# A change to a kernel

A Trainium2 kernel in Tile. Each change is traced through the code before it is run; then its result is given, and at the end why.

## The inputs

From the reference program:

~~~python
kernel_name = 'mk_xattn_seq_d2_seqx_r4_39c4d2'
~~~

The reference program's inputs, by name, type and shape:

~~~text
x: float32 [16, 128, 512]
ctx_2048: float32 [16, 128, 512]
L0_xattn_ln1_w: float32 [512]
L0_xattn_ln1_b: float32 [512]
L0_xattn_ln2_w: float32 [512]
L0_xattn_ln2_b: float32 [512]
L0_xattn_maa_x: float32 [512]
L0_xattn_maa_w1: float32 [512, 160]
L0_xattn_maa_w2: float32 [5, 32, 512]
L0_xattn_maa_stack: float32 [1, 5, 512]
L0_xattn_time_decay: float32 [512]
L0_xattn_td_w1: float32 [512, 64]
L0_xattn_td_w2: float32 [64, 512]
L0_xattn_u: float32 [32, 16, 1]
L0_xattn_Wr: float32 [512, 512]
L0_xattn_Wk: float32 [512, 512]
L0_xattn_Wv: float32 [512, 512]
L0_xattn_Wg: float32 [512, 512]
L0_xattn_Wo: float32 [512, 512]
L0_xattn_gn_w: float32 [512]
L0_xattn_gn_b: float32 [512]
L0_xattn_ffn_maa_k: float32 [512]
L0_xattn_ffn_maa_r: float32 [512]
L0_xattn_Wfk: float32 [512, 512]
L0_xattn_Wfr: float32 [512, 512]
L0_xattn_Wfv: float32 [512, 512]
L1_xattn_Wn: float32 [128, 128]
L1_xattn_bn: float32 [128]
L1_xattn_Wm: float32 [128, 128]
L1_xattn_bm: float32 [128]
L1_xattn_Wl: float32 [128, 128]
L1_xattn_bl: float32 [128]
L1_xattn_Wo: float32 [128, 128]
L1_xattn_bo: float32 [128]
~~~

## The kernel

This version passes the check below.

~~~python
from contextlib import ExitStack, nullcontext
import concourse.bass as bass
import concourse.tile as tile
from concourse import mybir
from concourse._compat import with_exitstack
FP = mybir.dt.float32
FPR = mybir.dt.float32r
I32 = mybir.dt.int32
AF = mybir.ActivationFunctionType
ALU = mybir.AluOpType
AX = mybir.AxisListType
B, L, E, H, S = 16, 128, 512, 32, 16
EPS = 1e-5
(V_LN1W, V_LN1B, V_MAAX, V_TD, V_U, V_GNW, V_GNB, V_LN2W, V_LN2B, V_FMK, V_FMR) = range(11)
NV = 11
n = 2
G = B // n
NT = n * L
PRO = (1, 2, 4, 8, 16)
LEV = (4, 8, 16)
WOFF = {2: 0, 4: 64, 8: 96, 16: 112, 32: 120}
OFF = [0, 1, 2, 3, 4, 4]
ORDER = [3, 4, 2, 1, 0, 5]
DLY = [-0.2, 0.2, 0.0, 0.4, 0.8, 0.4]
EARLY = {0: [0, 1], 1: [2, 3], 2: [4, 5, 6, 7]}
LASTX = 2
@with_exitstack
def rwkv_xattn_kernel(ctx: ExitStack, tc: tile.TileContext, a: dict, out: bass.AP):
    nc = tc.nc
    const = ctx.enter_context(tc.tile_pool(name="const", bufs=1))
    small = ctx.enter_context(tc.tile_pool(name="small", bufs=4))
    ps = ctx.enter_context(tc.tile_pool(name="ps", bufs=1, space=bass.MemoryType.PSUM))
    dr = ctx.enter_context(tc.tile_pool(name="dr", bufs=2, space=bass.MemoryType.DRAM))
    sb = ctx.enter_context(tc.tile_pool(name="sb", bufs=2))
    sb1 = ctx.enter_context(tc.tile_pool(name="sb1", bufs=1))
    xpool = ctx.enter_context(tc.tile_pool(name="xp", bufs=2))
    PSB = dict(bx=2, c=2, lv=2, ls=1, la=1)
    def T(tag, g=None, last=None):
        if g == G - 1 and last:
            tag = last
        return dict(tag=tag, bufs=PSB[tag])
    def load(name, shape, dt=FP):
        t = const.tile(shape, dt, name=name)
        nc.sync.dma_start(out=t, in_=a[name])
        return t
    def loadx(g):
        x = xpool.tile([128, n, 512], FP, name="x")
        nc.sync.dma_start(out=x, in_=a["x"][n * g : n * g + n].rearrange("b t e -> t b e"))
        return [x[:, b] for b in range(n)]
    def loadxn(g):
        t = [sb.tile([128, 512], FP, name="xn") for _ in range(n)]
        for b in range(n):
            nc.sync.dma_start(out=t[b], in_=a["x"][n * g + b])
        return t
    x0 = loadxn(0)
    vec = load("vec", [128, NV, 4])
    ident = load("ident", [128, 128])
    st = load("st", [128, 2, 4, B])
    w1 = load("maa_w1", [128, 4, 160])
    LATE = dict(td_w1=[128, 4, 64], td_w2=[128, 512], l1w=[128, 4, 128], l1b=[128, 4], emat=[128, 32], bdm=[128, 8, 16],
                lvm=[128, 3, 16], dgm=[128, 32])
    late = {k: const.tile(v, I32 if k in ("lvm", "dgm") else FP, name=k) for k, v in LATE.items()}
    td1, td2, l1w, l1b, emat, bdm, lvm, dgm = late.values()
    WnT, WmT, Wl, WoT = (l1w[:, i, :] for i in range(4))
    wcT = const.tile([128, 128], FP, name="wcT")
    cb = const.tile([128, 1], FP, name="cb")
    def load_late():
        for k in late:
            nc.sync.dma_start(out=late[k], in_=a[k])
        nc.vector.tensor_scalar(vec[:, V_GNW : V_GNB + 1, :], vec[:, V_GNW : V_GNB + 1, :], 0.5, None, ALU.mult)
        pc = ps.tile([128, 512], FP, name="pc", **T("ls"))
        nc.tensor.matmul(pc[:, 0:128], lhsT=Wl, rhs=WoT, start=True, stop=True)
        nc.tensor.matmul(pc[:, 128:129], lhsT=WoT, rhs=l1b[:, 2:3], start=True, stop=True)
        nc.vector.tensor_copy(wcT, pc[:, 0:128])
        nc.vector.tensor_tensor(cb, pc[:, 128:129], l1b[:, 3:4], ALU.add)
    mhalf = const.tile([128, 1], FP, name="mhalf")
    nc.gpsimd.memset(mhalf, -0.5)
    halft = const.tile([128, 1], FP, name="halft")
    nc.gpsimd.memset(halft, 0.5)
    stk = [const.tile([98, 5, 256], FPR, name=f"sk{i}") for i in range(2)]
    KX = const.tile([128, 4 * n, 8, 64], FP, name="KX")
    VX = const.tile([128, 4, 4, 128], FP, name="VX")
    AM = const.tile([128, n, 32, 32], FP, name="AM")
    PP = const.tile([128, 4, 516], FP, name="PP")
    def clear():
        for sk in stk:
            nc.gpsimd.memset(sk[96:98].bitcast(FP), 1.0)
        nc.gpsimd.memset(PP.rearrange("p a f -> p (a f)"), 0.0)
        nc.gpsimd.memset(KX.rearrange("p a h s -> p (a h s)"), 0.0)
        nc.gpsimd.memset(VX.rearrange("p c q f -> p (c q f)"), 0.0)
        nc.gpsimd.memset(AM.rearrange("p b h s -> p (b h s)"), 0.0)
    D = {}
    def rownorm(dst, xap, tag, how, ssum=None):
        sm = lambda nm, w=1: small.tile([128, w], FP, name=nm, tag=tag + nm)
        rs, nb = sm("rs"), sm("nb")
        lin = lambda o, i, scale, bias: nc.vector.tensor_scalar(o, i, scale, bias, ALU.mult, ALU.add)
        if how == "dve":
            st6, mv = sm("st6", 6), sm("mv", 2)
            nc.vector.bn_stats(st6, xap)
            nc.vector.bn_aggr(mv, st6)
            lin(nb, mv[:, 0:1], -1.0, 0.0)
            lin(rs, mv[:, 1:2], 1.0, EPS)
        else:
            if ssum is None:
                ssum = sm("su")
                nc.scalar.activation(dst, xap, AF.Identity, accum_out=ssum)
            lin(nb, ssum, -1.0 / E, 0.0)
            sq = sm("sq")
            nc.scalar.activation(dst, xap, AF.Square, bias=nb, accum_out=sq)
            lin(rs, sq, 1.0 / E, EPS)
        D["pow"] = nc.gpsimd.tensor_tensor(rs, rs, mhalf[:, 0:1], ALU.pow).ins
        nc.vector.tensor_tensor(nb, nb, rs, ALU.mult)
        nc.scalar.activation(dst, xap, AF.Identity, bias=nb, scale=rs)
    def axpb(dst, x, vi, y):
        for cc in range(4):
            nc.vector.scalar_tensor_tensor(dst[:, cc], x[:, cc], vec[:, vi, cc : cc + 1], y[:, cc], ALU.mult, ALU.add)
    w2s = const.tile([98, 5, 512], FPR, name="w2s")
    def stack_w2():
        a2 = a["maa_w2"].rearrange("p f e -> p (f e)")
        ws = w2s.rearrange("p f e -> p (f e)")
        for i in range(3):
            c = slice(1024 * i, min(1024 * i + 1024, 2560))
            w2 = sb.tile([128, 1024], FP, name="w2", tag="wb")[:, 0 : c.stop - c.start]
            for r in range(3):
                nc.sync.dma_start(out=w2[32 * r : 32 * r + 32], in_=a2[:, c])
            nc.vector.tensor_copy(ws[0:96, c], w2[0:96])
            nc.vector.tensor_tensor(ws[32:64, c], w2[32:64], ws[32:64, c].bitcast(FP), ALU.subtract)
        ms = sb.tile([128, 1024], FP, name="ms", tag="wb")[0:5]
        nc.sync.dma_start(out=ms[:, 0:512], in_=a["maa_stack"].rearrange("p f e -> (p f) e"))
        msh = sb.tile([128, 512], FPR, name="msh", tag="wb")[0:5]
        nc.vector.tensor_copy(msh, ms[:, 0:512])
        msl = sb.tile([128, 512], FPR, name="msl", tag="wc")[0:5]
        nc.vector.tensor_tensor(msl, ms[:, 0:512], msh.bitcast(FP), ALU.subtract)
        msD = dr.tile([2, 5, 512], FP, name="msD", bufs=1)
        nc.sync.dma_start(out=msD[0], in_=msh.bitcast(FP))
        nc.sync.dma_start(out=msD[1], in_=msl.bitcast(FP))
        nc.sync.dma_start(out=w2s[96:98].bitcast(FP), in_=msD)
    wvc = dr.tile([2, 128, 2, 512], FP, name="wvc", bufs=1)
    def center_wv():
        for m2 in range(2):
            wvs = sb.tile([128, 2, 512], FP, name="wvs", tag="wb")
            nc.sync.dma_start(out=wvs, in_=a["Wv"][m2])
            wv = wvs.rearrange("p m (h j) -> p (m h) j", j=16)
            mj = small.tile([128, 64], FP, name="mj", bufs=1)
            nc.vector.tensor_reduce(mj, wv, AX.X, ALU.add)
            nc.vector.tensor_scalar(mj, mj, 1.0 / S, None, ALU.mult)
            nc.vector.tensor_tensor(wv, wv, mj[:, :, None].to_broadcast([128, 64, 16]), ALU.subtract)
            nc.sync.dma_start(out=wvc[m2], in_=wvs)
    JORD = [0, 3, 1, 2, 4]
    def norm_T(xs, sidx, vw, vb, g, xT, how, ssum):
        xn = []
        for b in range(n):
            t = xs[b] if how == "dve" else sb.tile([128, 512], FP, name="xn")
            rownorm(t, xs[b], "ln", how, ssum[b])
            xn.append(t)
        nc.gpsimd.tensor_copy(xT[:, :, :, 0], st[:, sidx, :, n * g : n * g + n])
        for c0 in range(0, 4, 2):
            pt = ps.tile([128, 2, n, 128], FP, name="pt", **T("c"))
            for c in range(2):
                for b in range(n):
                    nc.tensor.transpose(pt[:, c, b], xn[b][:, 128 * (c0 + c) : 128 * (c0 + c) + 128], ident)
            for c in range(2):
                cc = c0 + c
                nc.scalar.activation(xT[:, cc, :, 1:129], pt[:, c], AF.Identity,
                                     bias=vec[:, vb, cc : cc + 1], scale=vec[:, vw, cc : cc + 1])
    def wpair(nm, m2):
        late = nm in ("Wo", "Wfk", "Wfr", "Wfv")
        t = sb.tile([128, 2, 512], FP, name="wb", tag="wc" if late else "wb", bufs=2)
        nc.sync.dma_start(out=t, in_=wvc[m2] if nm == "Wv" else a[nm][m2])
        return t
    def proj(nm, xm, m2):
        pj = ps.tile([128, 2, NT], FP, name="pj", **T("bx"))
        wb = wpair(nm, m2).rearrange("p m (c f) -> p m c f", c=4)
        for m in range(2):
            for cc in range(4):
                nc.tensor.matmul(pj[:, m], lhsT=wb[:, m, cc, :], rhs=xm[:, cc], start=cc == 0, stop=cc == 3)
        return pj.rearrange("p c (b t) -> p c b t", b=n)
    def stageB(g):
        D.setdefault(g, {})
        yield
        x = x0 if g == 0 else loadxn(g)
        xaT = sb.tile([128, 4, n, 129], FP, name="xaT")
        norm_T(x, 1, V_LN1W, V_LN1B, g, xaT, "dve", (None, None))
        yield
        sx = sb.tile([128, 4, n, 128], FP, name="sx")
        nc.vector.tensor_tensor(sx, xaT[:, :, :, 0:128], xaT[:, :, :, 1:129], ALU.subtract)
        xq = sb1.tile([128, 4, n, 128], FP, name="xq", tag="gt")
        axpb(xq, sx, V_MAAX, xaT[:, :, :, 1:129])
        if g == 0:
            with tc.issue_after(D["pow"]):
                clear()
            stack_w2()
            load_late()
        p1 = ps.tile([128, 2, NT], FP, name="p1", **T("c"))
        for cc in range(4):
            nc.tensor.matmul(p1[:, 0], lhsT=w1[:, cc, 0:128], rhs=xq[:, cc], start=cc == 0, stop=cc == 3)
        for cc in range(4):
            for q in range(4):
                nc.tensor.matmul(p1[32 * q : 32 * q + 32, 1, 0:64], lhsT=w1[:, cc, 128:160],
                                 rhs=xq[:, cc, q // 2, 64 * (q % 2) : 64 * (q % 2) + 64], start=cc == 0, stop=cc == 3)
        hl = sb1.tile([128, 2, 2, NT], FPR, name="thhl", tag="gt")
        th = sb.tile([128, 2, NT], FP, name="th", tag="xn")
        for k, f in enumerate((NT, 64)):
            nc.scalar.activation(th[:, k, 0:f], p1[:, k, 0:f], AF.Tanh)
            nc.scalar.copy(hl[:, 0, k, 0:f], th[:, k, 0:f])
            nc.vector.tensor_tensor(hl[:, 1, k, 0:f], th[:, k, 0:f], hl[:, 0, k, 0:f].bitcast(FP), ALU.subtract)
        sk = stk[g % 2]
        for i, j in enumerate(JORD):
            for q in range(4 if j == 4 else 1):
                src, c = (slice(32 * q, 32 * q + 32), slice(64 * q, 64 * q + 64)) if j == 4 else (slice(32 * j, 32 * j + 32), slice(0, NT))
                o = slice(0, c.stop - c.start)
                nc.vector.tensor_copy(sk[0:32, j, c], hl[src, 0, j // 4, o])
                nc.scalar.copy(sk[32:64, j, c], hl[src, 0, j // 4, o])
                (nc.vector.tensor_copy if (i + q) % 2 else nc.scalar.copy)(sk[64:96, j, c], hl[src, 1, j // 4, o])
        D[g].update(xaT=xaT, sx=sx)
        if g == 0:
            center_wv()
        yield
    def stageB2(g):
        d = D[g]
        xaT, sx, sk = d["xaT"], d["sx"], stk[g % 2]
        mixed = {}
        def mix(j):
            t = mixed.pop(j) if j in mixed else mix_(j)
            i = JORD.index(j)
            if i < 4:
                mixed[JORD[i + 1]] = mix_(JORD[i + 1])
            return t
        def mix_(j):
            xm = sb.tile([128, 4, n, 128], FP, name="xm", tag="xm")
            for c2 in range(2):
                px = ps.tile([128, 2, NT], FP, name="px", **T("bx"))
                for c in range(2):
                    cc = 2 * c2 + c
                    nc.tensor.matmul(px[:, c], lhsT=w2s[:, j, 128 * cc : 128 * cc + 128], rhs=sk[:, j],
                                     start=True, stop=True)
                sl = slice(2 * c2, 2 * c2 + 2)
                nc.vector.tensor_tensor(xm[:, sl], px.rearrange("p c (b t) -> p c b t", b=n), sx[:, sl], ALU.mult)
                nc.vector.tensor_tensor(xm[:, sl], xm[:, sl], xaT[:, sl, :, 1:129], ALU.add)
            return xm
        def do_w():
            xm = mix(1)
            pd = ps.tile([128, L], FP, name="pd", **T("bx"))
            for cc in range(4):
                for b in range(n):
                    nc.tensor.matmul(pd[64 * b : 64 * b + 64], lhsT=td1[:, cc, :], rhs=xm[:, cc, b], start=cc == 0,
                                     stop=cc == 3)
            dt = sb1.tile([128, L], FP, name="dt")
            nc.scalar.activation(dt, pd, AF.Tanh)
            w = sb1.tile([128, 4, n, 128], FP, name="w")
            pw = [ps.tile([128, 4, L], FP, name="pw", **T("bx")) for _ in range(n)]
            for m in range(4):
                for b in range(n):
                    f = slice(64 * b, 64 * b + 64)
                    nc.tensor.matmul(pw[b][:, m], lhsT=td2[f, 128 * m : 128 * m + 128], rhs=dt[f], start=True, stop=True)
            for m in range(4):
                for b in range(n):
                    nc.scalar.activation(w[:, m, b], pw[b][:, m], AF.Exp, bias=vec[:, V_TD, m : m + 1])
            nc.scalar.activation(w, w, AF.Exp, scale=-1.0)
            d["w"] = w
        def chan(nm, j, name):
            xm = mix(j)
            t = sb.tile([128, 4, n, 128], FP, name=name)
            for m2 in range(2):
                nc.scalar.copy(t[:, 2 * m2 : 2 * m2 + 2], proj(nm, xm, m2))
            d[name] = t
        def do_v():
            xm = mix(2)
            wbs = [wpair("Wv", m2) for m2 in range(2)]
            vt = sb.tile([128, n, 512], FP, name="vt")
            for b in range(n):
                pv = ps.tile([128, 512], FP, name="pv", **T("bx"))
                for m in range(4):
                    nc.tensor.matmul(pv, lhsT=xm[:, m, b], rhs=wbs[m // 2][:, m % 2], start=m == 0, stop=m == 3)
                nc.scalar.copy(vt[:, b], pv)
            d["vt"] = vt
            vD = d["vD"] = dr.tile([128, n, 512], FP, name="vD")
            nc.sync.dma_start(out=vD, in_=vt)
        def do_g():
            xm = mix(4)
            gt = sb1.tile([128, 4, n, 128], FP, name="gt", tag="gt")
            for m2 in range(2):
                pj4 = proj("Wg", xm, m2)
                sl = slice(2 * m2, 2 * m2 + 2)
                nc.scalar.activation(gt[:, sl], pj4, AF.Tanh, scale=0.5)
                nc.vector.scalar_tensor_tensor(gt[:, sl], gt[:, sl], 1.0, pj4, ALU.add, ALU.mult)
            gD = dr.tile([128, 4, n, 128], FP, name="gD", bufs=4)
            d["last"] = nc.sync.dma_start(out=gD, in_=gt)
            d["gD"] = gD
        for j in JORD:
            (lambda: chan("Wk", 0, "k"), do_w, do_v, lambda: chan("Wr", 3, "r"), do_g)[j]()
            yield
    def stageR(g):
        d = D[g]
        k, r, w, vt = d["k"], d["r"], d["w"], d["vt"]
        wl = sb1.tile([128, 4 * n, 124], FP, name="wl")
        src = w.rearrange("p c b t -> p (c b) t")
        for m in PRO:
            v = src.rearrange("p a (k s) -> p a k s", s=2)
            dst = wl[:, :, WOFF[2 * m] : WOFF[2 * m] + 64 // m]
            nc.vector.tensor_tensor(dst, v[:, :, :, 0], v[:, :, :, 1], ALU.mult)
            src = dst
        kf, rf = (t.rearrange("p c b t -> p (c b) t") for t in (k, r))
        s0 = sb1.tile([128, n, 4, 16], FP, name="s0")
        nc.sync.dma_start(out=s0.rearrange("p b c j -> p (b c j)"), in_=a["s0"][g])
        sm = small.tile([128, n, 4], FP, name="sm")
        nc.vector.tensor_reduce(sm, s0, AX.X, ALU.add)
        nc.vector.tensor_scalar(sm, sm, 1.0 / S, None, ALU.mult)
        nc.vector.tensor_tensor(s0, s0, sm[:, :, :, None].to_broadcast([128, n, 4, 16]), ALU.subtract)
        dg = PP.rearrange("p a (s q) -> p a s q", s=4)
        four = lambda t, b, o, k: t[:, :, b].rearrange("p a (q s) -> p a s q", s=4)[:, :, o : o + k]
        ru = sb1.tile([128, 4, n, 128], FP, name="ru", tag="at")
        for cc in range(4):
            nc.scalar.activation(ru[:, cc], r[:, cc], AF.Identity, scale=vec[:, V_U, cc : cc + 1])
        def pairs(b):
            tt = lambda o, x, y: nc.vector.tensor_tensor(o, x, y, ALU.mult)
            tt(dg[:, :, :, 0:128:4], four(ru, b, 0, 4), four(k, b, 0, 4))
            tt(dg[:, :, 0:3, 1:129:4], four(r, b, 1, 3), four(k, b, 0, 3))
            kw = sb1.tile([128, 4, 2, 32], FP, name="kw")
            tt(kw, four(k, b, 0, 2), four(w, b, 1, 2))
            tt(dg[:, :, 0:2, 2:129:4], four(r, b, 2, 2), kw)
            tt(kw[:, :, 0], kw[:, :, 0], w[:, :, b, 2:128:4])
            tt(dg[:, :, 0, 3:129:4], r[:, :, b, 3:128:4], kw[:, :, 0])
            pq = ps.tile([128, 512], FP, name="pq", **T("lv"))
            for cc in range(4):
                nc.tensor.matmul(pq[32 * cc : 32 * cc + 32], lhsT=emat, rhs=PP[:, cc, 0:512], start=True, stop=True)
            pc = sb1.tile([128, 512], FP, name="pc4", tag="kt")
            nc.scalar.copy(pc, pq)
            p4 = ps.tile([128, 4, 4, 32], FP, name="p4", **T("lv"))
            for q in range(4):
                nc.tensor.transpose(p4[:, q].rearrange("p c h -> p (c h)"), pc[:, 128 * q : 128 * q + 128], ident)
            for cc in range(4):
                nc.vector.copy_predicated(
                    AM[:, b, 8 * cc : 8 * cc + 8].rearrange("p h (q s) -> p h q s", s=4),
                    dgm.rearrange("p (q s) -> p q s", s=4)[:, None].to_broadcast([128, 8, 8, 4]),
                    p4[:, :, cc, 0:8].rearrange("p s h -> p h s")[:, :, None].to_broadcast([128, 8, 8, 4]))
        def expand(li):
            m = LEV[li]
            ks = sb1.tile([128, 4 * n, 64], FP, name="ks", tag="sq")
            nc.scalar.copy(ks.rearrange("p a (q m) -> p a q m", m=m),
                           kf.rearrange("p a (q s m) -> p a q s m", s=2, m=m)[:, :, :, 0])
            for h in range(8):
                p = slice(16 * h, 16 * h + 16)
                nc.sync.dma_start(out=KX[p, :, h], in_=ks[p])
        def wblock(m, half):
            if m == 1:
                return w.rearrange("p c b (q s) -> p (c b) q s", s=2)[:, :, :, half : half + 1]
            v = wl[:, :, WOFF[m] : WOFF[m] + 128 // m].rearrange("p a (q s) -> p a q s", s=2)[:, :, :, half : half + 1]
            return v if m == 1 else v.to_broadcast([128, 4 * n, 64 // m, m])
        def decay(t, m, half):
            v = t.rearrange("p a (q s m) -> p a q s m", s=2, m=m)[:, :, :, half]
            nc.vector.tensor_tensor(v, v, wblock(m, 1 - half), ALU.mult)
        for b in range(n):
            pairs(b)
            yield
        decay(kf, 1, 0)
        decay(kf, 2, 0)
        expand(0)
        decay(kf, 4, 0)
        decay(rf, 1, 1)
        decay(rf, 2, 1)
        yield
        for li, m in enumerate(LEV):
            pl = []
            for b in range(n):
                t = ps.tile([128, 512], FP, name="pl", **T("lv"))
                pl.append(t)
                for cc in range(4):
                    for c in range(4):
                        cs = slice(32 * c, 32 * c + 32)
                        nc.tensor.matmul(t[cs, 128 * cc : 128 * cc + 128], lhsT=r[:, cc, b, cs],
                                         rhs=KX[:, n * cc + b, :, 16 * c : 16 * c + 16], start=True, stop=True)
            yield
            for b in range(n):
                nc.vector.copy_predicated(
                    AM[:, b].rearrange("p h (q s m) -> p h q s m", s=2, m=m)[:, :, :, 0],
                    lvm[:, li].rearrange("p (q m) -> p q m", m=m)[:, None].to_broadcast([128, 32, 16 // m, m]),
                    pl[b].rearrange("p (h q m) -> p h q m", h=32, m=m))
            decay(rf, m, 1)
            if li < 2:
                expand(li + 1)
                decay(kf, 2 * m, 0)
            yield
        y = sb1.tile([128, n, 512], FP, name="y")
        var = small.tile([128, n, 32], FP, name="var", bufs=2)
        for b in range(n):
            for q in range(4):
                nc.sync.dma_start(out=VX[32 * q : 32 * q + 32, :, q],
                                  in_=d["vD"][:, b, 128 * q : 128 * q + 128].rearrange("(c s) f -> s c f", s=32))
            pk = ps.tile([128, 512], FP, name="pk", **T("lv"))
            for cc in range(4):
                nc.tensor.transpose(pk[:, 128 * cc : 128 * cc + 128], k[:, cc, b], ident)
            kt = sb1.tile([128, 512], FP, name="kt")
            nc.scalar.copy(kt, pk)
            Sx = sb1.tile([128, 4, 4, 8, 16], FP, name="Sx")
            Sc = s0[:, b, :, None, :].to_broadcast([128, 4, 4, 16])
            def spread(c, src):
                o = Sx[:, c].rearrange("p m (a q) j -> p m a (q j)", a=2)
                nc.vector.tensor_tensor(o, src, bdm.rearrange("p (a q) j -> p a (q j)", a=2)[:, None].to_broadcast([128, 4, 2, 64]), ALU.mult)
            nc.vector.tensor_tensor(Sx[:, 0], s0[:, b, :, None, :].to_broadcast([128, 4, 8, 16]),
                                    bdm[:, None].to_broadcast([128, 4, 8, 16]), ALU.mult)
            vb = vt[:, b].rearrange("p (q x j) -> p x q j", q=4, x=8)
            yield
            pu = [ps.tile([128, 4, 4, 16], FP, name="pu", **T("lv")) for _ in range(2)]
            def gains(cs_):
                for cc in range(4):
                    for hf in range(2):
                        f = slice(64 * hf, 64 * hf + 64)
                        for c in cs_:
                            cs = slice(32 * c, 32 * c + 32)
                            nc.tensor.matmul(pu[c][f, cc], lhsT=kt[cs, 128 * cc + 64 * hf : 128 * cc + 64 * hf + 64],
                                             rhs=vb[cs, 2 * cc + hf], start=True, stop=True)
            gains((0, 1))
            yield
            for c in range(3):
                wc = wl.rearrange("p (c b) s -> p c b s", b=n)[:, :, b, WOFF[32] + c]
                Sn = sb.tile([128, 4, 4, 16], FP, name="Sn")
                nc.vector.tensor_tensor(Sn, Sc, wc[:, :, None, None].to_broadcast([128, 4, 4, 16]), ALU.mult)
                nc.vector.tensor_tensor(Sn, Sn, pu[c], ALU.add)
                if c == 0:
                    pu.append(ps.tile([128, 4, 4, 16], FP, name="pu", **T("lv")))
                    gains((2,))
                spread(c + 1, Sn.rearrange("p m q j -> p m (q j)")[:, :, None].to_broadcast([128, 4, 2, 64]))
                Sc = Sn
                yield
            at = sb1.tile([128, 8, 128], FP, name="at")
            for x4 in range(2):
                pa = ps.tile([128, 4, 128], FP, name="pa", **T("lv"))
                for x in range(4):
                    nc.tensor.transpose(pa[:, x], AM[:, b, 4 * (4 * x4 + x) : 4 * (4 * x4 + x) + 4].rearrange("p h s -> p (h s)"), ident)
                nc.scalar.copy(at[:, 4 * x4 : 4 * x4 + 4], pa)
            yield
            po = ps.tile([128, 512], FP, name="po", **T("lv"))
            for cc in range(4):
                for c in range(4):
                    cs = slice(32 * c, 32 * c + 32)
                    nc.tensor.matmul(po[cs, 128 * cc : 128 * cc + 128], lhsT=r[:, cc, b, cs],
                                     rhs=Sx[:, c, cc].rearrange("p h j -> p (h j)"), start=True, stop=True)
                for x in (2 * cc, 2 * cc + 1):
                    for c in range(4):
                        cs = slice(32 * c, 32 * c + 32)
                        nc.tensor.matmul(po[cs, 64 * x : 64 * x + 64], lhsT=at[:, x, cs],
                                         rhs=VX[:, c, :, 16 * x : 16 * x + 16], start=False, stop=True,
                                         skip_group_check=True)
            yield
            nc.scalar.copy(y[:, b], po)
            sq = sb1.tile([128, 512], FP, name="sq")
            nc.scalar.activation(sq, y[:, b], AF.Square)
            nc.vector.tensor_reduce(var[:, b], sq.rearrange("p (h j) -> p h j", j=16), AX.X, ALU.add)
            yield
        v, t, rs = (small.tile([128, n, 32], FP, name=q, bufs=2) for q in ("gv", "gt", "gr"))
        nc.vector.tensor_scalar(v, var, 1.0 / S, EPS, ALU.mult, ALU.add)
        nc.vector.tensor_scalar(t.bitcast(I32), v.bitcast(I32), 1, None, ALU.logical_shift_right)
        nc.vector.tensor_scalar(rs.bitcast(I32), t.bitcast(I32), -1, 0x5F3759DF, ALU.mult, ALU.add)
        for _ in range(4):
            nc.vector.tensor_tensor(t, rs, rs, ALU.mult)
            nc.vector.scalar_tensor_tensor(t, t, -0.5, v, ALU.mult, ALU.mult)
            nc.vector.scalar_tensor_tensor(rs, t, 1.5, rs, ALU.add, ALU.mult)
        y4 = y.rearrange("p b (h j) -> p (b h) j", j=16)
        nc.vector.tensor_tensor(y4, y4, rs.rearrange("p b h -> p (b h)")[:, :, None].to_broadcast([128, n * 32, 16]), ALU.mult)
        d["y"] = y
        yield
    def behind(g):
        return tc.issue_after(D[g]["last"].ins) if g < G else nullcontext()
    def stageC(g):
        d = D[g]
        with behind(g + 1):
            x = d["x"] = loadx(g)
            wo = [wpair("Wo", m2) for m2 in range(2)]
        d["ssum"] = [None, None]
        yT = sb1.tile([128, 4, n, 128], FP, name="yT")
        gt = sb1.tile([128, 4, n, 128], FP, name="gt2", tag="xk2")
        nc.sync.dma_start(out=gt, in_=d["gD"])
        for b in range(n):
            pt = ps.tile([128, 4, 128], FP, name="py", **T("c"))
            for m in range(4):
                nc.tensor.transpose(pt[:, m], d["y"][:, b, 128 * m : 128 * m + 128], ident)
            for m in range(4):
                nc.scalar.activation(yT[:, m, b], pt[:, m], AF.Identity, bias=vec[:, V_GNB, m : m + 1],
                                     scale=vec[:, V_GNW, m : m + 1])
        nc.vector.tensor_tensor(yT, yT, gt, ALU.mult)
        xcT = sb1.tile([128, 4, n, 129], FP, name="xcT")
        sx2 = sb1.tile([128, 4, n, 128], FP, name="sx2")
        xk2 = sb1.tile([128, 4, n, 128], FP, name="xk2")
        def tokmajor(wname, act, use, wbs=None):
            wbs = wbs or [wpair(wname, m2) for m2 in range(2)]
            for b in range(n):
                pt = ps.tile([128, 512], FP, name="ptk", **T("c"))
                for m in range(4):
                    nc.tensor.matmul(pt, lhsT=act[:, m, b], rhs=wbs[m // 2][:, m % 2], start=m == 0, stop=m == 3)
                use(b, pt)
        def add(b, y, nm):
            su = small.tile([128, 1], FP, name=nm)
            nc.vector.scalar_tensor_tensor(x[b], y, 1.0, x[b], ALU.mult, ALU.add, accum_out=su)
            return su
        ssum = [None, None]
        def use_o(b, p):
            ssum[b] = add(b, p, "su2")
        tokmajor("Wo", yT, use_o, wo)
        yield
        norm_T(x, 0, V_LN2W, V_LN2B, g, xcT, "act", ssum)
        xc = xcT[:, :, :, 1:129]
        nc.vector.tensor_tensor(sx2, xcT[:, :, :, 0:128], xc, ALU.subtract)
        axpb(xk2, sx2, V_FMK, xc)
        axpb(sx2, sx2, V_FMR, xc)
        yield
        kk = sb1.tile([128, 4, n, 128], FP, name="kk", tag="yT")
        for m2 in range(2):
            pj = ps.tile([128, 2, NT], FP, name="pj", **T("c"))
            wb = wpair("Wfk", m2).rearrange("p m (c f) -> p m c f", c=4)
            for m in range(2):
                for cc in range(4):
                    nc.tensor.matmul(pj[:, m], lhsT=wb[:, m, cc, :], rhs=xk2[:, cc], start=cc == 0, stop=cc == 3)
            q = kk[:, 2 * m2 : 2 * m2 + 2]
            nc.scalar.activation(q, pj.rearrange("p c (b t) -> p c b t", b=n), AF.Relu)
            nc.scalar.activation(q, q, AF.Square)
        yield
        def use_r(b, p):
            t = sx2[:, :, b]
            nc.scalar.activation(t, p.rearrange("p (c t) -> p c t", c=4), AF.Tanh, scale=0.5)
            nc.scalar.activation(t, t, AF.Identity, scale=0.5, bias=halft)
        tokmajor("Wfr", sx2, use_r)
        yield
        def use_f(b, p):
            r = sx2[:, :, b]
            nc.vector.tensor_tensor(r, r, p.rearrange("p (c t) -> p c t", c=4), ALU.mult)
            xv = x[b].rearrange("p (c t) -> p c t", c=4)
            su = small.tile([128, 1], FP, name="su3")
            nc.vector.scalar_tensor_tensor(xv, r, 1.0, xv, ALU.mult, ALU.add, accum_out=su)
            d["ssum"][b] = su
        tokmajor("Wfv", kk, use_f)
        yield
    def inorm(xap, tag, how, ssum=None, tile_=dict(tag="l1n", bufs=1)):
        xn = sb.tile([128, 512], FP, name="l1n", **tile_)
        rownorm(xn, xap, tag, how, ssum)
        return xn
    def context(g, b):
        i = b % 2
        xs = sb1.tile([128, 512], FP, name="xs", tag=("yT", "xk2")[i])
        nc.sync.dma_start(out=xs, in_=a["ctx"][n * g + b])
        xsn = inorm(xs, "xs", "dve", None, dict(tag="e", bufs=2))
        mv = sb1.tile([128, 1024], FP, name="MVe", tag=("xcT", "sx2")[i])
        pm = ps.tile([128, 512], FP, name="pm", **T("ls"))
        nc.tensor.matmul(pm, lhsT=WmT, rhs=xsn, start=True, stop=True)
        nc.scalar.activation(mv[:, 0:512], pm, AF.Identity, bias=l1b[:, 1:2])
        pV = ps.tile([128, 512], FP, name="pV", **T("la"))
        for sc in range(4):
            sl = slice(128 * sc, 128 * sc + 128)
            nc.tensor.matmul(pV[:, sl], lhsT=xs[:, sl], rhs=wcT, start=True, stop=True)
        nc.scalar.copy(mv[:, 512:1024], pV)
        mvD = dr.tile([128, 1024], FP, name="mvD", bufs=16)
        nc.sync.dma_start(out=mvD, in_=mv)
        D.setdefault(g, {}).setdefault("mvD", []).append(mvD)
    def stageE(gs):
        for g in gs:
            for b in range(n):
                context(g, b)
                yield
    def stageX(g):
        d = D[g]
        d["MV"] = []
        for b in range(n):
            if g == G - 1:
                mv = sb.tile([128, 1024], FP, name="MVl", tag="xm")
            else:
                mv = sb.tile([128, 1024], FP, name="MV")
            with behind(g + 2):
                nc.sync.dma_start(out=mv, in_=d["mvD"][b])
            d["MV"].append(mv)
            yield
    def stageLb(g, b):
        d = D[g]
        xb = d["x"][b]
        mv = d["MV"][b]
        Mm, Vc = mv[:, 0:512], mv[:, 512:1024].rearrange("p (c t) -> p c t", c=4)
        xh = inorm(xb, "xh", "act", d["ssum"][b])
        pn = ps.tile([128, 512], FP, name="pn", **T("ls", g, ("lv", "bx")[b]))
        nc.tensor.matmul(pn, lhsT=WnT, rhs=xh, start=True, stop=True)
        Mn = sb.tile([128, 512], FP, name="Mn")
        nc.scalar.activation(Mn, pn, AF.Identity, bias=l1b[:, 0:1])
        for tt in range(4):
            tsl = slice(128 * tt, 128 * tt + 128)
            pS = ps.tile([128, 512], FP, name="pS", **T("ls", g, ("c", "lv")[b]))
            nc.tensor.matmul(pS, lhsT=Mn[:, tsl], rhs=Mm, start=True, stop=True)
            nm = small.tile([128, 3], FP, name="nm")
            nc.vector.tensor_reduce(nm[:, 0:1], pS, AX.X, ALU.max, negate=True)
            e = sb.tile([128, 512], FP, name="e")
            nc.scalar.activation(e, pS, AF.Exp, bias=nm[:, 0:1], accum_out=nm[:, 1:2])
            nc.vector.reciprocal(nm[:, 2:3], nm[:, 1:2])
            nc.scalar.activation(e, e, AF.Identity, scale=nm[:, 2:3])
            pA = ps.tile([128, 4, 128], FP, name="pA", **T("la", g, ("ls", "la")[b]))
            for sc in range(4):
                nc.tensor.transpose(pA[:, sc], e[:, 128 * sc : 128 * sc + 128], ident)
            AT = sb1.tile([128, 4, 128], FP, name="AT")
            nc.scalar.copy(AT, pA)
            pO = ps.tile([128, 128], FP, name="pO", **T("la", g, ("lv", "bx")[b]))
            for sc in range(4):
                nc.tensor.matmul(pO, lhsT=Vc[:, sc], rhs=AT[:, sc], start=sc == 0, stop=sc == 3)
            nc.vector.scalar_tensor_tensor(xb[:, tsl], pO, cb, xb[:, tsl], ALU.add, ALU.add)
            yield
        nc.sync.dma_start(out=out[n * g + b], in_=xb)
        yield
    def stageL(g):
        gens = [stageLb(g, b) for b in range(n)]
        while gens:
            for q in list(gens):
                try:
                    next(q)
                except StopIteration:
                    gens.remove(q)
            yield
    def interleave(streams):
        live = [[0, cnt, gen, dl, key] for gen, cnt, dl, key in streams]
        while live:
            live.sort(key=lambda s: s[3] + s[0] / s[1])
            s = next(s for s in live if all((q, s[4][1]) in done for q in NEED[s[4][0]]))
            try:
                next(s[2])
                s[0] += 1
            except StopIteration:
                live.remove(s)
                done.add(s[4])
    ST = [(stageB, 3), (stageB2, 5), (stageR, 30), (stageC, 5), (stageL, 6), (stageX, 2)]
    NEED = [(), (0,), (1,), (2,), (3, 5), (), ()]
    done = set()
    def step_of(k, g):
        if k == 5 and g == G - 1:
            return g + LASTX
        return g + OFF[k]
    for step in range(G + max(OFF)):
        streams = []
        for k in ORDER:
            for g in range(G):
                if step_of(k, g) == step:
                    streams.append((ST[k][0](g), ST[k][1], DLY[k], (k, g)))
        if step in EARLY:
            gs = EARLY[step]
            streams.append((stageE(gs), 2 * len(gs), 1, (6, step)))
        interleave(streams)
def _prep(np, inp):
    f = lambda nm: np.asarray(inp[nm])
    def rows(w):
        return w.reshape(4, 128, -1).transpose(1, 0, 2)
    def pairs(w):
        return w.reshape(2, 2, 128, 512).transpose(0, 2, 1, 3)
    def blocks(w):
        return pairs(w.reshape(4, 128, 4, 128).transpose(2, 1, 0, 3).reshape(4, 128, 512))
    L0 = lambda nm: f("L0_xattn_" + nm)
    L1 = lambda nm: f("L1_xattn_" + nm)
    r = {}
    r["x"] = f("x")
    ctx = f("ctx_2048")
    r["ctx"] = ctx
    for nm in ("Wk", "Wr", "Wg", "Wfk"):
        r[nm] = blocks(L0(nm).T)
    r["Wv"] = pairs(L0("Wv").T.reshape(512, 8, 4, 16).transpose(0, 2, 1, 3).reshape(512, 512))
    for nm in ("Wo", "Wfr", "Wfv"):
        r[nm] = pairs(L0(nm).T)
    r["maa_w1"] = rows(L0("maa_w1"))
    r["td_w1"] = rows(L0("td_w1"))
    r["td_w2"] = np.concatenate([L0("td_w2")] * 2)
    r["maa_w2"] = L0("maa_w2").transpose(1, 0, 2)
    r["maa_stack"] = L0("maa_stack").reshape(1, 5, 512)
    vs = [L0("ln1_w"), L0("ln1_b"), L0("maa_x"), L0("time_decay"), L0("u").reshape(512), L0("gn_w"),
          L0("gn_b"), L0("ln2_w"), L0("ln2_b"), L0("ffn_maa_k"), L0("ffn_maa_r")]
    r["vec"] = np.stack(vs).reshape(NV, 4, 128).transpose(2, 0, 1)
    r["st"] = ctx[:, 0:2].reshape(B, 2, 4, 128).transpose(3, 1, 2, 0)
    s0 = ctx[:, 2:18].reshape(G, n, 4, 8, 16, 16)
    r["s0"] = s0.transpose(0, 3, 4, 1, 2, 5).reshape(G, 128, n * 64)
    r["l1w"] = np.stack([L1("Wn").T, L1("Wm").T, L1("Wl"), L1("Wo").T], axis=1)
    r["l1b"] = np.stack([L1("bn"), L1("bm"), L1("bl"), L1("bo")], axis=1)
    r["ident"] = np.eye(128, dtype=np.float32)
    p = np.arange(128)
    r["emat"] = (p[:, None] // 16 == np.arange(32)).astype(np.float32)
    r["bdm"] = np.repeat(r["emat"][:, 0:8, None], 16, 2)
    t = p % 32
    q = np.arange(16)
    lv = []
    for m in LEV:
        s = q // m * 2 * m + q % m
        lv.append((t[:, None] // (2 * m) == s // (2 * m)) & (t[:, None] % (2 * m) >= m))
    r["lvm"] = np.stack(lv, 1).astype(np.int32)
    r["dgm"] = (t[:, None] // 4 == np.arange(32) // 4).astype(np.int32)
    return {k: np.ascontiguousarray(v) for k, v in r.items()}
def kernel(**inputs):
    import numpy as _np
    import concourse.bacc as _bacc
    import concourse.tile as _tile
    from concourse import mybir as _mybir
    from concourse.bass_utils import run_bass_kernel_spmd as _run
    nc = _bacc.Bacc("TRN2", target_bir_lowering=False, num_devices=1, dynamic_dma_scratch_size=1024)
    arrays, args = {}, {}
    for name, v in _prep(_np, inputs).items():
        arrays[f"in_{name}_dram"] = v
        args[name] = nc.dram_tensor(f"in_{name}_dram", v.shape, _mybir.dt.from_np(v.dtype), kind="ExternalInput").ap()
    o = nc.dram_tensor("out_0_dram", (B, L, E), FP, kind="ExternalOutput").ap()
    with _tile.TileContext(nc, schedule_with_timeline_sim=True) as tc:
        rwkv_xattn_kernel(tc, args, o)
    r = _run(nc, [arrays], core_ids=[0])
    return r.results[0]["out_0_dram"]
~~~

## The check

Each version is built for the chip and then run in the instruction-level simulator with its race detector on. The run must end, and the outputs must be finite and agree with the reference within bounds. A version can fail by a data race, a semaphore race, a deadlock, NaN or inf, wrong values, a read of memory that it has not written, or a refusal by the build. The simulator fills memory that was never written with NaN and refuses most reads of bytes that still belong to an earlier tile. Tile gives a tile its slot at its first write; tiles of one tag take their slots in the order in which the code first writes them, while other ready work may be reordered; a deadlock over slots is found when the kernel is built.

## Change 1, to the kernel above

~~~diff
--- before.py
+++ after.py
@@ -57,20 +57,32 @@
     ident = load("ident", [128, 128])
     st = load("st", [128, 2, 4, B])
     w1 = load("maa_w1", [128, 4, 160])
-    LATE = dict(td_w1=[128, 4, 64], td_w2=[128, 512], l1w=[128, 4, 128], l1b=[128, 4], emat=[128, 32], bdm=[128, 8, 16],
+    LATE = dict(td_w1=[128, 4, 64], td_w2=[128, 512], l1b=[128, 4], emat=[128, 32], bdm=[128, 8, 16],
                 lvm=[128, 3, 16], dgm=[128, 32])
     late = {k: const.tile(v, I32 if k in ("lvm", "dgm") else FP, name=k) for k, v in LATE.items()}
-    td1, td2, l1w, l1b, emat, bdm, lvm, dgm = late.values()
-    WnT, WmT, Wl, WoT = (l1w[:, i, :] for i in range(4))
+    td1, td2, l1b, emat, bdm, lvm, dgm = late.values()
+    wq = const.tile([128, 131], FP, name="wq")
+    wqT, q0, vk, kk0 = wq[:, 0:128], wq[:, 128:129], wq[:, 129:130], wq[:, 130:131]
     wcT = const.tile([128, 128], FP, name="wcT")
     cb = const.tile([128, 1], FP, name="cb")
     def load_late():
         for k in late:
             nc.sync.dma_start(out=late[k], in_=a[k])
+        l1w = sb.tile([128, 4, 128], FP, name="l1w", tag="e", bufs=2)
+        nc.sync.dma_start(out=l1w, in_=a["l1w"])
+        Wn, Wm, Wl, WoT = (l1w[:, i, :] for i in range(4))
         nc.vector.tensor_scalar(vec[:, V_GNW : V_GNB + 1, :], vec[:, V_GNW : V_GNB + 1, :], 0.5, None, ALU.mult)
         pc = ps.tile([128, 512], FP, name="pc", **T("ls"))
         nc.tensor.matmul(pc[:, 0:128], lhsT=Wl, rhs=WoT, start=True, stop=True)
         nc.tensor.matmul(pc[:, 128:129], lhsT=WoT, rhs=l1b[:, 2:3], start=True, stop=True)
+        bnr = sb.tile([128, 128], FP, name="bnr", tag="e", bufs=2)
+        nc.vector.tensor_scalar(bnr, ident, 0.0, l1b[:, 0:1], ALU.mult, ALU.add)
+        pq = pc[:, 129:260]
+        nc.tensor.matmul(pq[:, 0:128], lhsT=Wm, rhs=Wn, start=True, stop=True)
+        nc.tensor.matmul(pq[:, 128:129], lhsT=Wn, rhs=l1b[:, 1:2], start=True, stop=True)
+        nc.tensor.matmul(pq[:, 129:130], lhsT=Wm, rhs=l1b[:, 0:1], start=True, stop=True)
+        nc.tensor.matmul(pq[:, 130:131], lhsT=bnr, rhs=l1b[:, 1:2], start=True, stop=True)
+        nc.vector.tensor_copy(wq, pq)
         nc.vector.tensor_copy(wcT, pc[:, 0:128])
         nc.vector.tensor_tensor(cb, pc[:, 128:129], l1b[:, 3:4], ALU.add)
     mhalf = const.tile([128, 1], FP, name="mhalf")
@@ -316,7 +328,7 @@
             tt = lambda o, x, y: nc.vector.tensor_tensor(o, x, y, ALU.mult)
             tt(dg[:, :, :, 0:128:4], four(ru, b, 0, 4), four(k, b, 0, 4))
             tt(dg[:, :, 0:3, 1:129:4], four(r, b, 1, 3), four(k, b, 0, 3))
-            kw = sb1.tile([128, 4, 2, 32], FP, name="kw")
+            kw = sb1.tile([128, 4, 2, 32], FP, name="kw", tag="sq")
             tt(kw, four(k, b, 0, 2), four(w, b, 1, 2))
             tt(dg[:, :, 0:2, 2:129:4], four(r, b, 2, 2), kw)
             tt(kw[:, :, 0], kw[:, :, 0], w[:, :, b, 2:128:4])
@@ -530,7 +542,7 @@
             d["ssum"][b] = su
         tokmajor("Wfv", kk, use_f)
         yield
-    def inorm(xap, tag, how, ssum=None, tile_=dict(tag="l1n", bufs=1)):
+    def inorm(xap, tag, how, ssum=None, tile_=dict(tag="l1n", bufs=2)):
         xn = sb.tile([128, 512], FP, name="l1n", **tile_)
         rownorm(xn, xap, tag, how, ssum)
         return xn
@@ -541,8 +553,8 @@
         xsn = inorm(xs, "xs", "dve", None, dict(tag="e", bufs=2))
         mv = sb1.tile([128, 1024], FP, name="MVe", tag=("xcT", "sx2")[i])
         pm = ps.tile([128, 512], FP, name="pm", **T("ls"))
-        nc.tensor.matmul(pm, lhsT=WmT, rhs=xsn, start=True, stop=True)
-        nc.scalar.activation(mv[:, 0:512], pm, AF.Identity, bias=l1b[:, 1:2])
+        nc.tensor.matmul(pm, lhsT=wqT, rhs=xsn, start=True, stop=True)
+        nc.scalar.activation(mv[:, 0:512], pm, AF.Identity, bias=q0)
         pV = ps.tile([128, 512], FP, name="pV", **T("la"))
         for sc in range(4):
             sl = slice(128 * sc, 128 * sc + 128)
@@ -550,7 +562,14 @@
         nc.scalar.copy(mv[:, 512:1024], pV)
         mvD = dr.tile([128, 1024], FP, name="mvD", bufs=16)
         nc.sync.dma_start(out=mvD, in_=mv)
-        D.setdefault(g, {}).setdefault("mvD", []).append(mvD)
+        pb = ps.tile([128, 4], FP, name="pb", **T("ls"))
+        for sc in range(4):
+            nc.tensor.matmul(pb[:, sc : sc + 1], lhsT=xsn[:, 128 * sc : 128 * sc + 128], rhs=vk, start=True, stop=True)
+        bt = small.tile([128, 4], FP, name="bt")
+        nc.scalar.activation(bt, pb, AF.Identity, bias=kk0)
+        btD = dr.tile([1, 512], FP, name="btD", bufs=16)
+        nc.sync.dma_start(out=btD.rearrange("o (c s) -> s (o c)", c=4), in_=bt)
+        D.setdefault(g, {}).setdefault("mvD", []).append((mvD, btD))
     def stageE(gs):
         for g in gs:
             for b in range(n):
@@ -562,30 +581,29 @@
         for b in range(n):
             if g == G - 1:
                 mv = sb.tile([128, 1024], FP, name="MVl", tag="xm")
+                bb = sb.tile([128, 512], FP, name="BBl", tag="xaT")
             else:
                 mv = sb.tile([128, 1024], FP, name="MV")
+                bb = sb.tile([128, 512], FP, name="BB")
             with behind(g + 2):
-                nc.sync.dma_start(out=mv, in_=d["mvD"][b])
-            d["MV"].append(mv)
+                nc.sync.dma_start(out=mv, in_=d["mvD"][b][0])
+                nc.sync.dma_start(out=bb, in_=d["mvD"][b][1].to_broadcast([128, 512]))
+            d["MV"].append((mv, bb))
             yield
     def stageLb(g, b):
         d = D[g]
         xb = d["x"][b]
-        mv = d["MV"][b]
-        Mm, Vc = mv[:, 0:512], mv[:, 512:1024].rearrange("p (c t) -> p c t", c=4)
+        mv, bb = d["MV"][b]
+        Qm, Vc = mv[:, 0:512], mv[:, 512:1024].rearrange("p (c t) -> p c t", c=4)
         xh = inorm(xb, "xh", "act", d["ssum"][b])
-        pn = ps.tile([128, 512], FP, name="pn", **T("ls", g, ("lv", "bx")[b]))
-        nc.tensor.matmul(pn, lhsT=WnT, rhs=xh, start=True, stop=True)
-        Mn = sb.tile([128, 512], FP, name="Mn")
-        nc.scalar.activation(Mn, pn, AF.Identity, bias=l1b[:, 0:1])
         for tt in range(4):
             tsl = slice(128 * tt, 128 * tt + 128)
             pS = ps.tile([128, 512], FP, name="pS", **T("ls", g, ("c", "lv")[b]))
-            nc.tensor.matmul(pS, lhsT=Mn[:, tsl], rhs=Mm, start=True, stop=True)
+            nc.tensor.matmul(pS, lhsT=xh[:, tsl], rhs=Qm, start=True, stop=True)
             nm = small.tile([128, 3], FP, name="nm")
-            nc.vector.tensor_reduce(nm[:, 0:1], pS, AX.X, ALU.max, negate=True)
             e = sb.tile([128, 512], FP, name="e")
-            nc.scalar.activation(e, pS, AF.Exp, bias=nm[:, 0:1], accum_out=nm[:, 1:2])
+            nc.vector.tensor_tensor_reduce(e, pS, bb, -1.0, 3.4e38, ALU.add, ALU.min, nm[:, 0:1])
+            nc.scalar.activation(e, e, AF.Exp, bias=nm[:, 0:1], scale=-1.0, accum_out=nm[:, 1:2])
             nc.vector.reciprocal(nm[:, 2:3], nm[:, 1:2])
             nc.scalar.activation(e, e, AF.Identity, scale=nm[:, 2:3])
             pA = ps.tile([128, 4, 128], FP, name="pA", **T("la", g, ("ls", "la")[b]))
@@ -667,7 +685,7 @@
     r["st"] = ctx[:, 0:2].reshape(B, 2, 4, 128).transpose(3, 1, 2, 0)
     s0 = ctx[:, 2:18].reshape(G, n, 4, 8, 16, 16)
     r["s0"] = s0.transpose(0, 3, 4, 1, 2, 5).reshape(G, 128, n * 64)
-    r["l1w"] = np.stack([L1("Wn").T, L1("Wm").T, L1("Wl"), L1("Wo").T], axis=1)
+    r["l1w"] = np.stack([L1("Wn"), L1("Wm"), L1("Wl"), L1("Wo").T], axis=1)
     r["l1b"] = np.stack([L1("bn"), L1("bm"), L1("bl"), L1("bo")], axis=1)
     r["ident"] = np.eye(128, dtype=np.float32)
     p = np.arange(128)
~~~

### Trace

1. The diff in order.
 - `LATE` loses `l1w`. The const pool gains `wq` [128,131], viewed as `wqT, q0, vk, kk0`.
 - `load_late` loads `l1w` into `sb` tag "e", adds `bnr` in the same tag, and adds four matmuls into `pc[:, 129:260]` plus one copy to `wq`.
 - `kw` moves to `sb1` tag "sq". `l1n` goes from 1 to 2 buffers.
 - `context` uses `wqT`/`q0`, then adds `pb` (PSUM "ls"), `bt` (small) and `btD` (DRAM, 16 buffers). The `mvD` list now holds pairs.
 - `stageX` adds `BB`, or `BBl` in tag "xaT", and a broadcast DMA.
 - `stageLb` drops `pn` and `Mn`, multiplies `xh` by `Qm`, and replaces the max reduction with `tensor_tensor_reduce`.
 - `_prep` stops transposing Wn and Wm.

2. Algebra of the scores. The old value is (Wn x + bn)^T (Wm s + bm), which has four terms: x^T Wn^T Wm s, x^T Wn^T bm, bn^T Wm s and bn^T bm. A matmul gives `lhsT.T @ rhs`.
 - `lhsT=Wm, rhs=Wn` gives Wm^T Wn. With `wqT` as lhsT, `pm` becomes Wn^T Wm s.
 - `lhsT=Wn, rhs=l1b[:, 1:2]` gives Wn^T bm, the bias `q0`.
 - `lhsT=Wm, rhs=l1b[:, 0:1]` gives Wm^T bn, which is `vk`.
 - `bnr` is 0*ident + bn in every column, so `lhsT=bnr, rhs=bm` puts bn.bm on all 128 partitions.
 All four terms are present. The host array now carries `L1("Wn"), L1("Wm")` plain, which these products need. `Wl` and `WoT` are unchanged.

3. Columns and bits in `pc`. Columns 0..127, 128, 129..256, 257, 258 and 259 are written. `pq` has 131 columns and `wq` has 131, so shapes agree, and 260*4 = 1040 bytes fit the 2048-byte bank. Does a later `start=True` damage an earlier result? The Trainium skill's PSUM page says the first-matmul flag clears written bits over the bank, not data. Each output here is one complete matmul with no later accumulation, so the numbers stand.

4. Is `wq` written before `context` reads it? Step 0 runs stageB(0) with delay -0.2 and count 3, and stageE with delay 1. The keys of stageB are -0.2, 0.13, 0.47 and 0.8, all below 1. `load_late` is therefore emitted before the first `context`, and Tile tracks the read of `wq`.

5. Tag "e", two slots of 2048 bytes. `l1w` takes 2048 bytes and `bnr` takes 512. First writes run `l1w`, `bnr`, then `xsn` of context 0, which needs the release of `l1w`. The last `l1w` reads are matmuls inside `load_late`, none of which waits on a later "e" tile. `xsn` now lives until the `pb` matmuls, still inside one `context` call. In `stageLb` each `e` dies at the `pA` transposes before the yield. No cycle.

6. PSUM tag "ls", one slot. `pb` is written after `pm`, whose only reader is the activation into `mv`. That activation waits on no `pb`. The next `pm` waits for `bt`'s activation, which waits on a `small` slot out of four, freed by a DMA. stageE runs in steps 0 to 2, while stageL starts at step 4, so they never mix in "ls". In the last group the removed `pn` only takes away users of "lv" and "bx".

7. `kw` in "sq" with one slot: `kw` is 1024 bytes, while `ks` and `sq` are 2048. Within `pairs(b)` its last read is the multiply into `dg[:, :, 0, 3:129:4]`, before any yield. `ks` lives inside `expand` and `sq` inside one segment. R streams of different g fall in different steps. No holder spans a later allocation.

8. Is `l1n` deep enough? `xh` is now read by `lhsT=xh[:, tsl]` in all four trips, across yields. stageL alternates b=0 and b=1, so two are live. Slots are now 2. The third `xh` belongs to stageL(g+1) in the next step, after both generators end. A single slot would have trapped b=1 behind b=0, but `bufs=2` closes it.

9. `BB`, two slots, two tiles per g. X(g) runs at step g+4 with L(g), and L needs (3,5) of the same g. BB(g+1) comes one step later, after the reads of L(g). The last group: X(7) runs at 7+2 = 9 and takes "xaT". xaT(7) is last read in stageB2(7), step 8, and no later stageB exists, so both 4128-byte slots are free for the two `BBl` tiles until step 11. `behind(g + 2)` needs `D[g+2]["last"]`, set in step g+3, one step earlier.

10. `btD`: 16 contexts, with `bufs=16`. The view `"o (c s) -> s (o c)"` with c=4 is [128,4] and matches `bt`. Element (s, c) goes to 128c+s, while `pb[:, sc]` is column block sc of `xsn`, so the index equals the column of `Qm`. The read is a zero-stride source of [128,512], and a source may repeat by the Trainium skill's DMA page. The write has 4-byte runs, 512 in all; that page calls this one descriptor per element, slow, and the 65,535 limit is far away. Whether the builder objects to a non-contiguous last dimension is not shown.

11. The new Vector instruction: `tensor_tensor_reduce(e, pS, bb, -1.0, 3.4e38, ALU.add, ALU.min, nm[:, 0:1])`. Inputs are one PSUM and one SBUF tensor, within the one-PSUM-input rule. Read as out = (in0 add in1) * scale with a min reduction seeded by the scalar, `e` = -(S) and `nm[:, 0:1]` = min(-S) = -max S. Then `Exp` with `scale=-1.0` and bias gives exp(S - max), at most 1. The seed 3.4e38 lies below the fp32 maximum, so it is finite. Argument order and scale semantics are not printed; two floats followed by two ops fit this reading. The in-place `Exp` is elementwise, and its sum goes to `nm[:, 1:2]`, a different column.

12. SBUF space per partition: l1w -2048, wq +524 (544 padded), kw -1024, l1n +2048, Mn -4096, BB +4096, bt up to +128. The sum is about -352 bytes, so a passing layout still fits. PSUM keeps its 8 banks.

13. Accuracy: the product Wn^T Wm is formed in fp32 and only reassociates the sums, so the softmax input moves at rounding level.

14. Nothing found breaks an order, a slot or a value. The riskiest new access is the long-lived `xh`, closed by `dict(tag="l1n", bufs=2)`. What doubt remains is in the builder's handling of `tensor_tensor_reduce` and of the scattered `btD` write. The forecast is a pass.

Verdict before the run: it passes the check (chance of passing: 80 in 100).

### Result

The version passed the check.

## Why change 1 passed

A near version deadlocked:

~~~text
DeadlockException: Deadlock detected!
Tile l1n_3732 (needed by I-3737, InstActivation from kernel.py::121) is waiting for a slot of tag 'l1n' (without tag= or offset=, a tile's tag is its name) of pool 'sb' (bufs=1); all of that tag's slots are held by l1n_3701.
Tile xcT_5411 (needed by I-5613, InstTensorCopy from kernel.py::168) is waiting for a slot of tag 'xcT' (without tag= or offset=, a tile's tag is its name) of pool 'sb1' (bufs=1); all of that tag's slots are held by xcT_4305.
[cut]
~~~

From that version to this one:

~~~diff
--- before.py
+++ after.py
@@ -329,5 +329,5 @@
             tt(dg[:, :, :, 0:128:4], four(ru, b, 0, 4), four(k, b, 0, 4))
             tt(dg[:, :, 0:3, 1:129:4], four(r, b, 1, 3), four(k, b, 0, 3))
-            kw = sb1.tile([128, 4, 2, 32], FP, name="kw")
+            kw = sb1.tile([128, 4, 2, 32], FP, name="kw", tag="sq")
             tt(kw, four(k, b, 0, 2), four(w, b, 1, 2))
             tt(dg[:, :, 0:2, 2:129:4], four(r, b, 2, 2), kw)
@@ -543,5 +543,5 @@
         tokmajor("Wfv", kk, use_f)
         yield
-    def inorm(xap, tag, how, ssum=None, tile_=dict(tag="l1n", bufs=1)):
+    def inorm(xap, tag, how, ssum=None, tile_=dict(tag="l1n", bufs=2)):
         xn = sb.tile([128, 512], FP, name="l1n", **tile_)
         rownorm(xn, xap, tag, how, ssum)
~~~

The riskiest point is the lifetime of `xh`. The change removes `pn` and `Mn`, so the score matmul reads `lhsT=xh[:, tsl]` in all four trips of `tt`, across yields. `stageL` alternates its two generators, so `xh` of b=1 is first written after trip 0 of b=0, while b=0 still has three trips to read from its own `xh`. Two tiles must be live together, and `dict(tag="l1n", bufs=2)` gives them two slots.

The near version kept `bufs=1`. Its message says that l1n_3732 waits for a slot and l1n_3701 holds the only one. Only `stageLb` uses the default tag of `inorm`, so both are `xh` tiles, and by their order those of b=1 and b=0. The other line that differs moves `kw` into tag "sq"; it saves 1024 bytes and touches no `l1n` tile. The cycle follows from the rule, given with the check, that tiles of one tag are first written in code order. The `e` tile of b=0, trip 1, comes after the `e` tile of b=1, trip 0. That one needs `xh` of b=1, whose slot frees only after trip 3 of b=0. The xcT line is likely a consequence; the message is cut.

The kernel before the change was safe with one slot, because the only reader of `xh` was the `pn` matmul, in the same segment.

The trace in hindsight. The forecast was right. Step 8 decided it: it counted two live `xh` tiles and said one slot "would have trapped b=1 behind b=0", which the near version's deadlock bears out. It did not write out the closing link through tag "e". The pass settles for build and simulator the doubts of steps 10 and 11, where the `btD` write and the argument order and scale of `tensor_tensor_reduce` rested on builder behaviour not printed. The chip was not run.

To carry over. When a change removes an intermediate copy so that later loop trips read the source tile directly, across the yields of interleaved generators, count how many source tiles are live at once and compare that with the tag's `bufs`.
